# A change to a kernel

A Trainium2 kernel in raw Bass. Each change is traced through the code before it is run; then its result is given, and at the end why.

## The inputs

From the reference program:

~~~python
kernel_name = 'mk_rec_standalone_d1_rec_r8_511c1a'
~~~

The reference program's inputs, by name, type and shape:

~~~text
r_x_dense: float32 [512, 13]
r_x_sparse: int32 [512, 26]
L0_rec_emb_tables: float32 [26, 6250, 64]
L0_rec_w1: float32 [2002, 2002]
L0_rec_b1: float32 [2002]
L0_rec_w2: float32 [2002, 1]
L0_rec_b2: float32 [1]
~~~

## The kernel

This version passes the check below.

~~~python
from contextlib import ExitStack
import concourse.bass as bass
from concourse import mybir
ALU = mybir.AluOpType
ACT = mybir.ActivationFunctionType
AX = mybir.AxisListType
F32 = mybir.dt.float32
F32R = mybir.dt.float32r
I32 = mybir.dt.int32
U32 = mybir.dt.uint32
P = 128
BATCH, DENSE, FIELDS, VOCAB, K = 512, 13, 26, 6250, 64
PAIRS = FIELDS * (FIELDS - 1) // 2
HID = DENSE + FIELDS * K + PAIRS
BT = BATCH // P
Q = 32
WIDE = FIELDS // 4
LAST = WIDE
GROUPS_Z = WIDE + 1
ZT = FIELDS // 2
GROUP_TILES = [[2 * g, 2 * g + 1] for g in range(WIDE)] + [[ZT - 1]]
GROUP_GATHERS = [4] * WIDE + [2]
GROUP_ORDER = [LAST] + list(range(WIDE))
ARRIVALS = ([(bt, g) for g in GROUP_ORDER[:-2] for bt in (0, 1)] + [(bt, g) for bt in (0, 1) for g in GROUP_ORDER[-2:]]
            + [(bt, g) for g in GROUP_ORDER for bt in (2, 3)])
N_GATHERS = sum(GROUP_GATHERS[g] for _, g in ARRIVALS)
GROUP_OF = {t: g for g in range(GROUPS_Z) for t in GROUP_TILES[g]}
ROWS_G = FIELDS * FIELDS
HALF = FIELDS // 2
BLOCK_A = [9, 9, 7]
INNER = [n * HALF for n in BLOCK_A]
IT = len(BLOCK_A)
NT = ZT + IT
INNER_AT = [0, 0, DENSE]
ONES_AT = DENSE + INNER[-1]
KROWS = [P] * ZT + INNER[:-1] + [ONES_AT + 1]
INNER_TILES = list(range(ZT, NT))
CHUNKS = [[(0, 502), (502, 500)], [(1002, 500), (1502, 500)]]
HALF_AT = [0, 1002]
HALF_W = [1002, 1000]
CHUNK_COLS = [[slice(at - HALF_AT[h], at - HALF_AT[h] + width) for at, width in CHUNKS[h]] for h in (0, 1)]
HW = max(HALF_W)
BANK = 512
RAW = 5
HL = 7
ER = 5
PACE = 128
WARM = 25
EARLY = 2
AHEAD = 6
PATIENCE = 0.5
SOON = 4
GROUPS = P // 4
PER_BANK = 4
ROUNDS = GROUPS // PER_BANK
ORDER_Z = [t for g in GROUP_ORDER for t in GROUP_TILES[g]]
PIECES = ([("A", t, h) for g in GROUP_ORDER for h in (1, 0) for t in GROUP_TILES[g]]
          + [("A", t, h) for h in (0, 1) for t in INNER_TILES]
          + [("B1", t, 1) for t in ORDER_Z + INNER_TILES]
          + [("B2", t, 0) for t in ORDER_Z + INNER_TILES])
PIECE = {key: n for n, key in enumerate(PIECES)}
SLOT = {(0, 0, "all"): 0, (0, 1, "z"): 3, (1, 0, "all"): 1, (1, 1, "all"): 2, (0, 1, "inner"): 3,
        (2, 1, "z"): 0, (3, 1, "all"): 1, (2, 0, "all"): 2, (3, 0, "all"): 3, (2, 1, "inner"): 0}
AUX = {0: 3, 1: 3, 2: 0, 3: 0}
ET_PARTS = [(LAST, LAST + 1), (0, 2), (2, 4), (4, 5), (5, 6)]
GRAM_ROUNDS = ([((bt, rnd, rnd % 2),) for bt in (0, 1) for rnd in range(ROUNDS)]
               + [((2, rnd, 0), (3, rnd, 1)) for rnd in range(ROUNDS)])
HELD = [n for n, r in enumerate(GRAM_ROUNDS) if r[0][:2] >= (2, 1)]
GRAM_BACK = [max([m for m in range(n) if {x[2] for x in GRAM_ROUNDS[m]} & {x[2] for x in r}], default=None)
             for n, r in enumerate(GRAM_ROUNDS)]
def cell_of(bt, t, h):
    if (bt, h) in ((0, 1), (2, 1)):
        return (bt, h, "inner" if t >= ZT else "z")
    return (bt, h, "all")
def product(ph, t, h, bt):
    return ("product", PIECE[ph, t, h], bt)
def mixed(a, b, every=1):
    out, b = [], list(b)
    for n, item in enumerate(a):
        out.append(item)
        if b and n % every == every - 1:
            out.append(b.pop(0))
    return out + b
def make_todo():
    def a_group(g, bt):
        return [product("A", t, h, bt) for h in (1, 0) for t in GROUP_TILES[g]]
    def b_group(ph, h, g):
        return [product(ph, t, h, bt) for bt in (2, 3) for t in GROUP_TILES[g]]
    def inner(ph, h, bt):
        return [product(ph, t, h, bt) for t in INNER_TILES]
    def gram(bts):
        return [("gram", n) for n, r in enumerate(GRAM_ROUNDS) if {x[0] for x in r} == bts]
    todo = []
    for g in GROUP_ORDER[:-2]:
        todo += a_group(g, 0) + a_group(g, 1)
    (p4, p5), (q4, q5) = [[a_group(g, bt) for g in GROUP_ORDER[-2:]] for bt in (0, 1)]
    todo += p4 + p5[:3] + q4[:3] + p5[3:]
    todo += mixed(gram({0}), q4[3:])
    todo += q5 + gram({1})
    todo += inner("A", 0, 0) + inner("A", 1, 0) + inner("A", 0, 1) + inner("A", 1, 1)
    first = [b_group("B1", 1, g) for g in GROUP_ORDER[:2]]
    todo += [s for bt in (2, 3) for f in first for s in f if s[2] == bt]
    for g in GROUP_ORDER[2:5]:
        todo += b_group("B1", 1, g)
    todo += b_group("B2", 0, LAST) + b_group("B2", 0, 0) + b_group("B1", 1, 4) + b_group("B2", 0, 1)
    todo += b_group("B1", 1, 5)
    rest = [s for g in (2, 3, 4, 5) for s in b_group("B2", 0, g)]
    todo += mixed(rest[:9], gram({2, 3})) + rest[9:]
    todo += inner("B1", 1, 2) + inner("B1", 1, 3)
    todo += inner("B2", 0, 2) + inner("B2", 0, 3)
    return todo
def piece_of(step):
    return PIECES[step[1]]
def key_of(step):
    t = piece_of(step)[1]
    return (step[2], GROUP_OF[t] if t < ZT else None)
def cell_at(step):
    ph, t, h = piece_of(step)
    return cell_of(step[2], t, h)
def et_wide(part):
    return ET_PARTS[part][1] - ET_PARTS[part][0] > 1
def part_of(g):
    return next(p for p, (a, b) in enumerate(ET_PARTS) if a <= g < b)
PE_LEN = {"product": 1.38, "gram": 0.98}
ACT_LEN = {"hi": 1.05, "x24": 0.55, "x_hi": 0.43, "et": 0.43, "evac": 0.40, "park": 0.62}
DVE_LEN = {"lo": 0.70, "turn": 0.46, "x24": 0.60, "x_lo": 0.44, "et": 0.34, "evac": 0.40, "park": 0.70, "drain": 0.86}
HOP = 0.08
NEVER = 1.0e9
def length(engine, op):
    if op[0] == "et" and et_wide(op[2]):
        return 0.65 if engine == "act" else 0.46
    if op[0] in ("x_hi", "x_lo") and op[2] is None:
        return 0.78
    if op[0] == "drain" and op[1][2] == "inner":
        return 1.6
    return (ACT_LEN if engine == "act" else DVE_LEN)[op[0]]
def make_orders():
    todo = make_todo()
    pieces = []
    for s in todo:
        if s[0] == "product" and s[1] not in pieces:
            pieces.append(s[1])
    rank = {n: m for m, n in enumerate(pieces)}
    uses = {n: [s for s in todo if s[:2] == ("product", n)] for n in pieces}
    cells, keys = {}, {}
    for s in todo:
        if s[0] == "product":
            cells.setdefault(cell_at(s), []).append(s)
            keys.setdefault(key_of(s), []).append(s)
    rounds = [n for n in range(len(GRAM_ROUNDS))]
    bts_of = {n: [bt for bt, rnd, _ in GRAM_ROUNDS[n]] for n in rounds}
    starts_of = {n: [bt for bt, rnd, _ in GRAM_ROUNDS[n] if rnd == 0] for n in rounds}
    follower = {}
    for n in rounds:
        if GRAM_BACK[n] is not None:
            for m in range(n):
                if {x[2] for x in GRAM_ROUNDS[m]} & {x[2] for x in GRAM_ROUNDS[n]}:
                    follower.setdefault(m, n)
    order_of_cells = {}
    for s in todo:
        if s[0] == "product":
            c = cell_at(s)
            order_of_cells.setdefault(SLOT[c], [])
            if c not in order_of_cells[SLOT[c]]:
                order_of_cells[SLOT[c]].append(c)
    clock = {"act": 1.0, "dve": 4.4, "pe": 0.0}
    pool_at, queue_at = 3.6, 0.0
    done, ready = {}, {"act": {}, "dve": {}}
    orders = {"act": [], "dve": [], "pe": [], "sp": []}
    sp_events = []
    w_landed, x_landed, left = [], [], list(todo)
    next_hi = 0
    e_landed = []
    pe_done = {}
    def offer(engine, op, at):
        ready[engine][op] = at
    def load(m, at):
        nonlocal queue_at
        queue_at = max(at + 1.4, queue_at) + 2.1
        w_landed.append(queue_at)
        sp_events.append((at, ("load", m)))
    def gather():
        nonlocal pool_at
        while len(e_landed) < len(ARRIVALS):
            k = len(e_landed)
            if k >= ER:
                if ("turn", k - ER) not in done:
                    return
                pool_at = max(pool_at, done["turn", k - ER] + HOP)
            pool_at += (1.3 if k < 2 else 1.49) * GROUP_GATHERS[ARRIVALS[k][1]]
            e_landed.append(pool_at + 2.3)
    def all_done(things):
        if any(x not in done for x in things):
            return None
        return max([done[x] for x in things], default=0.0)
    def et_ops(bt, parts=range(len(ET_PARTS))):
        return [("et", bt, p, i, h) for p in parts for i in range(2 if ET_PARTS[p][0] == LAST else 4) for h in (0, 1)]
    def evac_ops(n, bt=None):
        return [("evac", n, u, s) for u, x in enumerate(GRAM_ROUNDS[n]) if bt in (None, x[0]) for s in range(4)]
    def gram_rounds(bt):
        return [n for n in rounds if bt in bts_of[n]]
    offered = set()
    def offer_once(engine, op, at):
        if (engine, op) not in offered:
            offered.add((engine, op))
            offer(engine, op, at)
    def update():
        nonlocal next_hi
        gather()
        while len(w_landed) < len(pieces):
            m = len(w_landed)
            if m < EARLY:
                load(m, 1.2)
            elif m < EARLY + 2:
                load(m, e_landed[m - EARLY])
            elif m < RAW:
                load(m, w_landed[-1] - 2.0)
            elif ("lo", m - RAW, 1) in done:
                load(m, done["lo", m - RAW, 1] + HOP)
            else:
                break
        while next_hi < len(w_landed):
            free = 0.0
            if next_hi >= HL:
                free = all_done([("p",) + s for s in uses[pieces[next_hi - HL]]])
                if free is None:
                    break
            offer_once("act", ("hi", next_hi), max(w_landed[next_hi], free + HOP))
            next_hi += 1
        for k, (bt, g) in enumerate(ARRIVALS[:len(e_landed)]):
            if ("turn", k) in done or (k and ("turn", k - 1) not in done):
                continue
            free = all_done(et_ops(bt - 2, [part_of(g)])) if bt >= 2 else 0.0
            if free is not None:
                offer_once("dve", ("turn", k), max(e_landed[k], free + HOP))
        for bt in range(BT):
            for part, (a, b) in enumerate(ET_PARTS):
                at = all_done([("x_lo", bt, g) for g in range(a, b)])
                free = all_done([("gram", n) for n in gram_rounds(bt - 2)]) if bt >= 2 else 0.0
                if at is not None and free is not None:
                    for op in et_ops(bt, [part]):
                        for engine in ("act", "dve"):
                            offer_once(engine, op, max(at, free + HOP))
            if bt < 2 or ("stored", bt - 2) in done:
                stored = done.get(("stored", bt - 2), 0.0)
                for n in gram_rounds(bt):
                    if ("gram", n) in done:
                        for op in evac_ops(n, bt):
                            for engine in ("act", "dve"):
                                offer_once(engine, op, max(done["gram", n], stored) + HOP)
            at = all_done([op for n in gram_rounds(bt) for op in evac_ops(n, bt)])
            if at is not None and ("stored", bt) not in done:
                done["stored", bt] = at + 3.2
                sp_events.append((at + HOP, ("bounce", bt)))
                offer_once("act", ("x_hi", bt, None), at + 6.1)
        for c, steps in cells.items():
            at = all_done([("p",) + s for s in steps])
            if at is None:
                continue
            if c[2] == "z":
                free = all_done([("drain", (0, 1, "inner"), q) for q in (0, 1)]) if c[0] == 2 else 0.0
                if free is not None:
                    offer_once("act", ("park", c[0]), max(at - 0.6, free + HOP))
                    offer_once("dve", ("park", c[0]), at + HOP)
            else:
                offer_once("dve", ("drain", c, 0), at - 0.6)
                if ("drain", c, 0) in done:
                    offer_once("dve", ("drain", c, 1), at + HOP)
    def pe_ready(s):
        if s[0] == "product":
            m = rank[s[1]]
            needs = [("x_lo",) + key_of(s), ("lo", m, 0)]
            if ("lo", m, 1) not in done:
                return None
            c = cell_at(s)
            row = order_of_cells[SLOT[c]]
            if not any(("p",) + x in done for x in cells[c]):
                if c[2] == "inner":
                    needs += [op for n in gram_rounds(1 if c[0] == 0 else 3) for op in evac_ops(n)]
                elif row.index(c):
                    before = row[row.index(c) - 1]
                    if before[2] == "z":
                        needs += [("park", before[0], e) for e in ("act", "dve")]
                    else:
                        needs += [("drain", before, q) for q in (0, 1)]
            at = all_done(needs)
            return None if at is None else max(at, done["lo", m, 1] - 0.65) + HOP
        n = s[1]
        needs = []
        if starts_of[n] == [0]:
            needs += [("park", 0, e) for e in ("act", "dve")]
        if starts_of[n] == [2, 3]:
            needs += [("park", 2, e) for e in ("act", "dve")]
        for bt in starts_of[n]:
            needs += et_ops(bt)
        for m in range(n):
            if follower.get(m) == n or m == GRAM_BACK[n]:
                needs += evac_ops(m)
        at = all_done(needs)
        return None if at is None else at + HOP
    def wanted(op):
        def step_at(steps, tail):
            at = clock["pe"]
            for s in left:
                if s in steps:
                    return at - tail
                at += PE_LEN[s[0]]
            return NEVER
        kind = op[0]
        if kind == "hi":
            return step_at(uses[pieces[op[1]]], 1.9)
        if kind == "lo":
            return step_at(uses[pieces[op[1]]], 0.75)
        if kind == "turn":
            bt, g = ARRIVALS[op[1]]
            return min(step_at(keys[bt, g], 2.6 if g == LAST else 1.5), e_landed[op[1]] + 5.0)
        if kind in ("x24", "x_hi", "x_lo"):
            key = (op[1], LAST) if kind == "x24" else op[1:]
            return step_at(keys[key], {"x24": 1.8, "x_hi": 1.0, "x_lo": 0.5}[kind])
        if kind == "et":
            rest = sum(o not in done for o in et_ops(op[1]))
            n = min(n for n in rounds if op[1] in starts_of[n])
            at = step_at([("gram", n)], 0.3 * rest)
            if op[1] < 2:
                later = [s for g in range(*ET_PARTS[op[2]]) for s in keys[op[1] + 2, g]]
                at = min(at, step_at(later, 2.5))
            return at
        if kind == "evac":
            n = op[1]
            at = NEVER
            if n in follower:
                at = step_at([("gram", follower[n])], 0.8)
            bt = GRAM_ROUNDS[n][op[2]][0]
            return min(at, step_at(keys[bt, None], 8.0))
        if kind == "park":
            return step_at([("gram", min(gram_rounds(op[1])))], 0.7)
        row = order_of_cells[SLOT[op[1]]]
        later = row[row.index(op[1]) + 1:]
        return step_at(cells[later[0]], 1.8) if later else NEVER
    def run(engine, op):
        begin = max(clock[engine], ready[engine].pop(op))
        other = "dve" if engine == "act" else "act"
        end = begin + length(engine, op)
        clock[engine] = end + 0.03
        orders[engine].append(op)
        kind = op[0]
        if kind in ("et", "evac"):
            ready[other].pop(op)
            done[op] = end
        elif kind == "x24":
            done[op + (engine,)] = end
            if op + (other,) in done:
                offer("act", ("x_hi", op[1], LAST), max(end, done[op + (other,)]) + HOP)
        elif kind == "park":
            done[op + (engine,)] = end
        elif kind == "turn":
            done[op] = end
            bt, g = ARRIVALS[op[1]]
            if g == LAST:
                offer("act", ("x24", bt), end + HOP)
                offer("dve", ("x24", bt), end + HOP)
            else:
                offer("act", ("x_hi", bt, g), end + HOP)
        elif kind == "x_hi":
            done[op] = end
            offer("dve", ("x_lo",) + op[1:], end + HOP)
        elif kind == "hi":
            done[op] = end
            for q in (0, 1):
                offer("dve", ("lo", op[1], q), end + HOP + 0.01 * q)
        else:
            done[op] = end
        update()
    update()
    while left or ready["act"] or ready["dve"]:
        engine = min(clock, key=lambda e: clock[e])
        others = min(clock[e] for e in clock if e != engine)
        if engine == "pe":
            near = []
            for s in left[:AHEAD]:
                near += [s] if s[0] != "gram" or all(x[0] != "gram" for x in near) else []
                if s[0] == "gram" and s[1] in HELD:
                    break
            can = [(at, n, s) for n, s in enumerate(near) if (at := pe_ready(s)) is not None]
            soon = [(n, at, s) for at, n, s in can if at <= clock["pe"] + (PATIENCE if n == 0 else 0.01)]
            if not soon:
                bump = min([at for at, n, s in can], default=NEVER)
                clock["pe"] = min(bump, max(others, clock["pe"]) + 0.02) if left else NEVER
                continue
            _, at, best = min(soon)
            clock["pe"] = max(clock["pe"], at)
            left.remove(best)
            orders["pe"].append(best)
            end = clock["pe"] + PE_LEN[best[0]]
            clock["pe"] = end
            if best[0] == "product":
                done[("p",) + best] = end
            else:
                done["gram", best[1]] = end
            update()
            continue
        can = [op for op, at in ready[engine].items() if at <= clock[engine] + 0.01]
        if not can:
            later = min(ready[engine].values(), default=NEVER)
            clock[engine] = min(max(later, clock[engine]), max(others, clock[engine]) + 0.02)
            continue
        run(engine, min(can, key=lambda op: (wanted(op), str(op))))
    orders["sp"] = [op for _, op in sorted(sp_events, key=lambda x: x[0])]
    return orders, pieces, clock
ORDERS, USED, _ = make_orders()
ACT_OPS, DVE_OPS, PE_OPS, SP_OPS = [ORDERS[e] for e in ("act", "dve", "pe", "sp")]
RANK = {n: m for m, n in enumerate(USED)}
PRODUCTS = [s for s in PE_OPS if s[0] == "product"]
CELLS = {}
for _k, _s in enumerate(PRODUCTS):
    CELLS.setdefault(cell_at(_s), []).append(_k)
FIRSTS = {ks[0] for ks in CELLS.values()}
RELEASE = {max(k for k, s in enumerate(PRODUCTS) if s[1] == n): n for n in USED}
RELEASED = [RELEASE[k] for k in sorted(RELEASE)]
CELL_ENDS = sorted(ks[-1] for ks in CELLS.values())
ENDED = [cell_at(PRODUCTS[k]) for k in CELL_ENDS]
OWN_ENDS = [k for k in CELL_ENDS if k not in RELEASE]
DRAINS = [op for op in DVE_OPS if op[0] == "drain"]
PARKED = [(0, 1, "z"), (2, 1, "z")]
X_HIS = [op[1:] for op in ACT_OPS if op[0] == "x_hi"]
X_LOS = [op[1:] for op in DVE_OPS if op[0] == "x_lo"]
ETS = {e: [op for op in ORDERS[e] if op[0] == "et"] for e in ("act", "dve")}
EVACS = {e: [op for op in ORDERS[e] if op[0] == "evac"] for e in ("act", "dve")}
def released_count(n):
    return RELEASED.index(n) + 1
def drained_count(cell):
    return max(k for k, op in enumerate(DRAINS) if op[1] == cell) + 1
def x_hi_count(bt, g):
    return X_HIS.index((bt, g)) + 1
def x_lo_count(bt, g):
    return X_LOS.index((bt, g)) + 1
def turned_count(bt, g):
    return ARRIVALS.index((bt, g)) + 1
def last_round(bt):
    return max(n for n, parts in enumerate(GRAM_ROUNDS) if bt in [x[0] for x in parts])
def et_count(engine, bt, parts):
    return max([k + 1 for k, op in enumerate(ETS[engine]) if op[1] == bt and op[2] in parts], default=0)
def evac_count(engine, rounds):
    return max([k + 1 for k, op in enumerate(EVACS[engine]) if op[1] in rounds], default=0)
def rounds_of(bt):
    return [n for n, parts in enumerate(GRAM_ROUNDS) if bt in [x[0] for x in parts]]
def rounds_ahead(n):
    return [m for m in range(n) if {x[2] for x in GRAM_ROUNDS[m]} & {x[2] for x in GRAM_ROUNDS[n]}]
def build(nc, dense_t, idx, base, emb, w1, w2, b2, out, gram_dram):
    with ExitStack() as ctx:
        def sb(name, shape, dt):
            return ctx.enter_context(nc.sbuf_tensor(name, shape, dt))
        def sem(name):
            return ctx.enter_context(nc.semaphore(name))
        x_idx = sb("x_idx", [P, N_GATHERS], I32)
        field_base = sb("field_base", [P, N_GATHERS], I32)
        wrap = sb("wrap", [P, N_GATHERS], F32)
        row_idx = sb("row_idx", [P, N_GATHERS], U32)
        ones = sb("ones", [P, P], F32)
        pace = sb("pace", [P, PACE], F32)
        warm = sb("warm", [P, 1], F32)
        E = sb("E", [P, ER, 4, K], F32)
        T = sb("T", [P, 2, WIDE, 2, P], F32)
        T6 = sb("T6", [P, 2, 2, 2, Q], F32)
        X24 = sb("X24", [P, 2, P], F32)
        ET = sb("ET", [P, GROUPS, 4, Q], F32)
        G = sb("G", [P, FIELDS, P], F32)
        x_in = sb("x_in", [P, BT, IT, P], F32)
        x_hi = sb("x_hi", [P, NT, BATCH], F32R)
        x_lo = sb("x_lo", [P, NT, BATCH], F32R)
        w_raw = sb("w_raw", [P, RAW, HW], F32)
        w_hi = sb("w_hi", [P, HL, HW], F32R)
        w_lo = sb("w_lo", [P, HL, HW], F32R)
        parked = sb("parked", [P, HALF_W[1]], F32)
        w2_all = sb("w2_all", [P, HID], F32)
        b2_all = sb("b2_all", [P, 1], F32)
        parts = sb("parts", [P, BT, 4], F32)
        logit = sb("logit", [P, BT], F32)
        result = sb("result", [P, BT], F32)
        slot = [ctx.enter_context(nc.psum_tensor(f"slot{n}", [P, 2 * BANK], F32)) for n in range(4)]
        idx_landed = sem("idx_landed")
        base_landed = sem("base_landed")
        idx_step = sem("idx_step")
        idx_ready = sem("idx_ready")
        consts_landed = sem("consts_landed")
        dense_landed = sem("dense_landed")
        ones_ready = sem("ones_ready")
        paced = sem("paced")
        table_ready = sem("table_ready")
        et_pad_ready = sem("et_pad_ready")
        ones_row_ready = sem("ones_row_ready")
        e_landed = [sem(f"e_landed{n}") for n in range(ER)]
        w_landed = [sem(f"w_landed{n}") for n in range(RAW)]
        turned = sem("turned")
        x24_by_act = sem("x24_by_act")
        x24_by_dve = sem("x24_by_dve")
        et_by_act = sem("et_by_act")
        et_by_dve = sem("et_by_dve")
        x_hi_ready = sem("x_hi_ready")
        x_split = sem("x_split")
        w_hi_ready = sem("w_hi_ready")
        w_split = sem("w_split")
        piece_done = sem("piece_done")
        half_done = sem("half_done")
        cell_done = sem("cell_done")
        parked_act = sem("parked_act")
        parked_dve = sem("parked_dve")
        summed = sem("summed")
        drained = sem("drained")
        gram_done = sem("gram_done")
        g_copied_act = sem("g_copied_act")
        g_copied_dve = sem("g_copied_dve")
        g_stored = sem("g_stored")
        x_in_landed = [sem(f"x_in_landed{bt}") for bt in range(BT)]
        logit_ready = sem("logit_ready")
        result_ready = sem("result_ready")
        out_stored = sem("out_stored")
        emb_rows = emb.rearrange("f v k -> (f v) k")
        def w_source(m):
            ph, t, h = PIECES[USED[m]]
            return w_raw[0:KROWS[t], m % RAW, 0:HALF_W[h]]
        def w_parts(m):
            ph, t, h = PIECES[USED[m]]
            return (w_hi[0:KROWS[t], m % HL, 0:HALF_W[h]], w_lo[0:KROWS[t], m % HL, 0:HALF_W[h]])
        def x_group(bt, g):
            b = slice(bt * P, (bt + 1) * P)
            if g == LAST:
                return X24[:, bt % 2, :], x_hi[:, ZT - 1, b], x_lo[:, ZT - 1, b]
            return T[:, bt % 2, g], x_hi[:, 2 * g:2 * g + 2, b], x_lo[:, 2 * g:2 * g + 2, b]
        INNER_PARTS = [(KROWS[ZT], slice(0, IT - 1)), (KROWS[NT - 1], slice(IT - 1, IT))]
        def x_inner_parts(bt, rows, tiles):
            b = slice(bt * P, (bt + 1) * P)
            return [x[0:rows, ZT + tiles.start:ZT + tiles.stop, b] for x in (x_hi, x_lo)]
        def x24_copy(bt, a, h):
            to = X24[64 * h:64 * h + 64, bt % 2, :].rearrange("k (j a s) -> k j a s", j=2, a=2)
            return to[:, :, a, :], T6[64 * a:64 * a + 64, bt % 2, :, h, :]
        def et_copy(bt, part, i, h):
            r = bt % 2
            a, b = ET_PARTS[part]
            to = ET[64 * r + Q * h:64 * r + Q * h + Q]
            if a == LAST:
                src = X24[64 * h + Q * i:64 * h + Q * i + Q, r, :].rearrange("k (j s) -> k j s", j=4)
                return to[:, :, :, 4 * WIDE + i].rearrange("k s j -> k j s"), src
            if b == a + 1:
                src = T[Q * i:Q * i + Q, r, a, h, :].rearrange("k (j s) -> k j s", j=4)
                return to[:, :, :, 4 * a + i].rearrange("k s j -> k j s"), src
            src = T[Q * i:Q * i + Q, r, a:b, h, :].rearrange("k g (j s) -> k g j s", j=4)
            at = to[:, :, :, 4 * a:4 * b].rearrange("k s j (g i) -> k g j s i", i=4)
            return at[:, :, :, :, i], src
        def gram_view(bt, s, bank):
            v = slot[AUX[bt]][Q * s:Q * s + FIELDS, bank * BANK:bank * BANK + PER_BANK * 4 * FIELDS]
            return v.rearrange("i (g s j) -> i j s g", g=PER_BANK, s=4)[:, :, s, :]
        def gram_place(r, s, rnd):
            return G[Q * r:Q * r + FIELDS, :, Q * s + PER_BANK * rnd:Q * s + PER_BANK * (rnd + 1)]
        def cell_end(k):
            if k in RELEASE:
                return piece_done, released_count(RELEASE[k])
            return cell_done, OWN_ENDS.index(k) + 1
        block = ctx.enter_context(nc.Block())
        @block.sync
        def _(sp):
            sp.dma_start(x_idx[:], idx).then_inc(idx_landed, 16)
            for op in SP_OPS:
                if op[0] == "load":
                    m = op[1]
                    ph, t, h = PIECES[USED[m]]
                    if EARLY <= m < EARLY + 2:
                        sp.wait_ge(e_landed[m - EARLY], 16 * GROUP_GATHERS[ARRIVALS[m - EARLY][1]])
                    if m >= RAW:
                        sp.wait_ge(w_split, 2 * (m - RAW + 1))
                    sp.dma_start(w_source(m), w1[t, 0:KROWS[t], HALF_AT[h]:HALF_AT[h] + HALF_W[h]])\
                      .then_inc(w_landed[m % RAW], 16)
                if op == ("load", HL + RAW):
                    sp.dma_start(w2_all[:], w2.rearrange("n o -> (o n)").partition_broadcast(P))\
                      .then_inc(consts_landed, 16)
                    sp.dma_start(b2_all[:], b2.partition_broadcast(P)).then_inc(consts_landed, 16)
                if op[0] == "bounce":
                    bt = op[1]
                    r = bt % 2
                    sp.wait_ge(g_copied_act, evac_count("act", rounds_of(bt)))
                    sp.wait_ge(g_copied_dve, evac_count("dve", rounds_of(bt)))
                    sp.dma_start(gram_dram[bt].rearrange("(i j) b -> i j b", i=FIELDS), G[Q * r:Q * r + FIELDS])\
                      .then_inc(g_stored, 16)
                    sp.wait_ge(g_stored, 16 * (bt + 1))
                    if bt == 0:
                        sp.wait_ge(ones_row_ready, 1)
                    a0 = 0
                    for m, n in enumerate(BLOCK_A):
                        flat = gram_dram[bt, (FIELDS + 1) * a0:(FIELDS + 1) * (a0 + n), :]
                        sp.dma_start(x_in[INNER_AT[m]:INNER_AT[m] + INNER[m], bt, m, :],
                                     flat.rearrange("(a d) b -> a d b", a=n)[:, 1:1 + HALF, :])\
                          .then_inc(x_in_landed[bt], 16)
                        a0 += n
            sp.wait_ge(result_ready, 1)
            sp.dma_start(out.rearrange("(p t) o -> p (t o)", t=BT), result[:]).then_inc(out_stored, 16)
            sp.wait_ge(out_stored, 16)
        @block.gpsimd
        def _(pool):
            nc.gpsimd.memset(ones[:], 1.0).then_inc(ones_ready, 1)
            nc.gpsimd.memset(ET[:, :, :, FIELDS:Q], 0.0).then_inc(et_pad_ready, 1)
            pool.wait_ge(idx_ready, 1)
            at = 0
            for k, (bt, g) in enumerate(ARRIVALS):
                if k >= ER:
                    pool.wait_ge(turned, k - ER + 1)
                for j in range(GROUP_GATHERS[g]):
                    nc.gpsimd.indirect_dma_start(
                        out=E[:, k % ER, j, :], out_offset=None, in_=emb_rows,
                        in_offset=bass.IndirectOffsetOnAxis(ap=row_idx[:, at:at + 1], axis=0))\
                      .then_inc(e_landed[k % ER], 16)
                    at += 1
                    if at == SOON:
                        pool.wait_ge(idx_ready, 2)
                    if at > SOON:
                        nc.gpsimd.memset(pace[:], 0.0).then_inc(paced, 1)
                        pool.wait_ge(paced, at - SOON)
        @block.scalar
        def _(act):
            act.dma_start(field_base[:], base).then_inc(base_landed, 16)
            act.dma_start(x_in[0:DENSE, :, IT - 1, :], dense_t).then_inc(dense_landed, 16)
            act.wait_ge(ones_ready, 1)
            nc.scalar.activation(warm[:], ones[:, 0:1], ACT.Sigmoid).then_inc(table_ready, 1)
            for op in ACT_OPS:
                if op[0] == "hi":
                    m = op[1]
                    act.wait_ge(w_landed[m % RAW], 16 * (m // RAW + 1))
                    if m >= HL:
                        act.wait_ge(piece_done, released_count(USED[m - HL]))
                    nc.scalar.copy(w_parts(m)[0], w_source(m)).then_inc(w_hi_ready, 1)
                if op[0] == "x24":
                    bt = op[1]
                    act.wait_ge(turned, turned_count(bt, LAST))
                    if bt >= 2:
                        act.wait_ge(et_by_dve, et_count("dve", bt - 2, [part_of(LAST)]))
                    for a in range(2):
                        last = nc.scalar.copy(*x24_copy(bt, a, 0))
                    last.then_inc(x24_by_act, 1)
                if op[0] == "x_hi":
                    bt, g = op[1:]
                    if g is None:
                        act.wait_ge(x_in_landed[bt], 16 * IT)
                        if bt == 0:
                            act.wait_ge(dense_landed, 16)
                            act.wait_ge(ones_row_ready, 1)
                        for rows, tiles in INNER_PARTS:
                            last = nc.scalar.copy(x_inner_parts(bt, rows, tiles)[0], x_in[0:rows, bt, tiles, :])
                        last.then_inc(x_hi_ready, 1)
                    else:
                        if g == LAST:
                            act.wait_ge(x24_by_act, bt + 1)
                            act.wait_ge(x24_by_dve, bt + 1)
                        else:
                            act.wait_ge(turned, turned_count(bt, g))
                        src, hi, lo = x_group(bt, g)
                        nc.scalar.copy(hi, src).then_inc(x_hi_ready, 1)
                if op[0] == "et":
                    bt, part, i, h = op[1:]
                    if bt >= 2:
                        act.wait_ge(gram_done, last_round(bt - 2) + 1)
                    nc.scalar.copy(*et_copy(bt, part, i, h)).then_inc(et_by_act, 1)
                if op[0] == "park":
                    act.wait_ge(half_done, ENDED.index((op[1], 1, "z")) + 1)
                    if op[1] == 2:
                        act.wait_ge(drained, drained_count((0, 1, "inner")))
                    nc.scalar.copy(parked[:, 0:500], slot[SLOT[op[1], 1, "z"]][:, 0:500]).then_inc(parked_act, 1)
                if op[0] == "evac":
                    n, u, s = op[1:]
                    bt, rnd, b = GRAM_ROUNDS[n][u]
                    act.wait_ge(gram_done, n + 1)
                    if bt >= 2 and rnd == 0:
                        act.wait_ge(g_stored, 16 * (bt - 1))
                    nc.scalar.copy(gram_place(bt % 2, s, rnd), gram_view(bt, s, b)).then_inc(g_copied_act, 1)
            act.wait_ge(logit_ready, 1)
            act.wait_ge(consts_landed, 32)
            nc.scalar.activation(result[:], logit[:], ACT.Sigmoid, bias=b2_all[:, 0:1]).then_inc(result_ready, 1)
        @block.vector
        def _(dve):
            dve.wait_ge(idx_landed, 16)
            for n, c in enumerate((slice(0, SOON), slice(SOON, N_GATHERS))):
                nc.vector.tensor_scalar(wrap[:, c], x_idx[:, c], 0.0, float(VOCAB), ALU.is_lt, ALU.mult)\
                  .then_inc(idx_step, 1)
                dve.wait_ge(idx_step, 2 * n + 1)
                nc.vector.scalar_tensor_tensor(out=wrap[:, c], in0=x_idx[:, c], scalar=float(VOCAB - 1), in1=wrap[:, c],
                                               op0=ALU.min, op1=ALU.add).then_inc(idx_step, 1)
                dve.wait_ge(idx_step, 2 * n + 2)
                if n == 0:
                    dve.wait_ge(base_landed, 16)
                nc.vector.scalar_tensor_tensor(out=row_idx[:, c], in0=wrap[:, c], scalar=0.0, in1=field_base[:, c],
                                               op0=ALU.max, op1=ALU.add).then_inc(idx_ready, 1)
            nc.vector.memset(x_in[96:ONES_AT + 1, :, IT - 1, :], 1.0).then_inc(ones_row_ready, 1)
            landed = [0] * ER
            for op in DVE_OPS:
                if op[0] == "lo":
                    m, q = op[1:]
                    if q == 0:
                        dve.wait_ge(w_hi_ready, m + 1)
                    hi, lo = w_parts(m)
                    cols = CHUNK_COLS[PIECES[USED[m]][2]][q]
                    nc.vector.tensor_tensor(lo[:, cols], w_source(m)[:, cols], hi[:, cols].bitcast(F32), ALU.subtract)\
                      .then_inc(w_split, 1)
                if op[0] == "turn":
                    k = op[1]
                    bt, g = ARRIVALS[k]
                    landed[k % ER] += 16 * GROUP_GATHERS[g]
                    dve.wait_ge(e_landed[k % ER], landed[k % ER])
                    if bt >= 2 and g == LAST:
                        dve.wait_ge(x24_by_act, bt - 1)
                    elif bt >= 2:
                        dve.wait_ge(et_by_act, et_count("act", bt - 2, [part_of(g)]))
                    if g == LAST:
                        src = E[:, k % ER, 0:2, :].rearrange("p j (h c) -> p j h c", h=2)
                        nc.vector.transpose(T6[:, bt % 2], src).then_inc(turned, 1)
                    else:
                        src = E[:, k % ER].rearrange("p j (h c) -> p j h c", h=2)
                        to = T[:, bt % 2, g].rearrange("p h (j s) -> p j h s", j=4)
                        nc.vector.transpose(to, src).then_inc(turned, 1)
                if op[0] == "x24":
                    bt = op[1]
                    dve.wait_ge(turned, turned_count(bt, LAST))
                    if bt >= 2:
                        dve.wait_ge(et_by_act, et_count("act", bt - 2, [part_of(LAST)]))
                    for a in range(2):
                        last = nc.vector.tensor_copy(*x24_copy(bt, a, 1))
                    last.then_inc(x24_by_dve, 1)
                if op[0] == "x_lo":
                    bt, g = op[1:]
                    dve.wait_ge(x_hi_ready, x_hi_count(bt, g))
                    if g is None:
                        for rows, tiles in INNER_PARTS:
                            hi, lo = x_inner_parts(bt, rows, tiles)
                            last = nc.vector.tensor_tensor(lo, x_in[0:rows, bt, tiles, :], hi.bitcast(F32), ALU.subtract)
                        last.then_inc(x_split, 1)
                    else:
                        src, hi, lo = x_group(bt, g)
                        nc.vector.tensor_tensor(lo, src, hi.bitcast(F32), ALU.subtract).then_inc(x_split, 1)
                if op[0] == "et":
                    bt, part, i, h = op[1:]
                    if bt >= 2:
                        dve.wait_ge(gram_done, last_round(bt - 2) + 1)
                    nc.vector.tensor_copy(*et_copy(bt, part, i, h)).then_inc(et_by_dve, 1)
                if op[0] == "park":
                    sem_end, count = cell_end(CELL_ENDS[ENDED.index((op[1], 1, "z"))])
                    dve.wait_ge(sem_end, count)
                    nc.vector.tensor_copy(parked[:, 500:1000], slot[SLOT[op[1], 1, "z"]][:, BANK:BANK + 500])\
                      .then_inc(parked_dve, 1)
                if op[0] == "evac":
                    n, u, s = op[1:]
                    bt, rnd, b = GRAM_ROUNDS[n][u]
                    dve.wait_ge(gram_done, n + 1)
                    if bt >= 2 and rnd == 0:
                        dve.wait_ge(g_stored, 16 * (bt - 1))
                    nc.vector.tensor_copy(gram_place(bt % 2, s, rnd), gram_view(bt, s, b)).then_inc(g_copied_dve, 1)
                if op[0] == "drain":
                    cell, q = op[1:]
                    bt, h, part = cell
                    c = ENDED.index(cell)
                    at, width = CHUNKS[h][q]
                    if op == DRAINS[0]:
                        dve.wait_ge(consts_landed, 32)
                    if q == 0:
                        dve.wait_ge(half_done, c + 1)
                    else:
                        sem_end, count = cell_end(CELL_ENDS[c])
                        dve.wait_ge(sem_end, count)
                    acc = slot[SLOT[cell]][:, q * BANK:q * BANK + width]
                    if part == "inner":
                        n = PARKED.index((bt, h, "z"))
                        dve.wait_ge(parked_act, n + 1)
                        nc.vector.tensor_tensor(acc, acc, parked[:, q * 500:q * 500 + 500], ALU.add).then_inc(summed, 1)
                        dve.wait_ge(summed, 2 * n + q + 1)
                    nc.vector.scalar_tensor_tensor(
                        out=acc, in0=acc, scalar=0.0, in1=w2_all[:, at:at + width], op0=ALU.max,
                        op1=ALU.mult, accum_out=parts[:, bt, 2 * h + q:2 * h + q + 1]).then_inc(drained, 1)
            dve.wait_ge(drained, len(DRAINS))
            nc.vector.tensor_reduce(logit[:], parts[:], AX.X, ALU.add).then_inc(logit_ready, 1)
        @block.tensor
        def _(pe):
            pe.wait_ge(ones_ready, 1)
            for n in range(WARM):
                nc.tensor.matmul(slot[0][:, 0:P], ones[:], ones[:], start=True, stop=True)
            used = {}
            k = 0
            for step in PE_OPS:
                if step[0] == "gram":
                    n = step[1]
                    starts = [bt for bt, rnd, _ in GRAM_ROUNDS[n] if rnd == 0]
                    if n == 0:
                        pe.wait_ge(et_pad_ready, 1)
                    if starts and starts[0] in (0, 2):
                        pe.wait_ge(parked_act, starts[0] // 2 + 1)
                        pe.wait_ge(parked_dve, starts[0] // 2 + 1)
                    if rounds_ahead(n):
                        pe.wait_ge(g_copied_act, evac_count("act", rounds_ahead(n)))
                        pe.wait_ge(g_copied_dve, evac_count("dve", rounds_ahead(n)))
                    for bt in starts:
                        pe.wait_ge(et_by_act, et_count("act", bt, range(len(ET_PARTS))))
                        pe.wait_ge(et_by_dve, et_count("dve", bt, range(len(ET_PARTS))))
                    for q in range(PER_BANK):
                        for bt, rnd, b in GRAM_ROUNDS[n]:
                            r = bt % 2
                            e = ET[64 * r:64 * r + 64, PER_BANK * rnd + q]
                            at = BANK * b + q * 4 * FIELDS
                            last = nc.tensor.matmul(slot[AUX[bt]][:, at:at + 4 * FIELDS], e.rearrange("k s f -> k (s f)"),
                                                    e[:, :, 0:FIELDS], start=True, stop=True)
                    last.then_inc(gram_done, 1)
                if step[0] == "product":
                    n, bt = step[1:]
                    ph, t, h = PIECES[n]
                    cell = cell_at(step)
                    s = SLOT[cell]
                    pe.wait_ge(x_split, x_lo_count(*key_of(step)))
                    first, end = k in FIRSTS, k in CELL_ENDS
                    if first:
                        if cell[2] == "inner":
                            pe.wait_ge(g_copied_act, evac_count("act", rounds_of(1 if bt == 0 else 3)))
                            pe.wait_ge(g_copied_dve, evac_count("dve", rounds_of(1 if bt == 0 else 3)))
                        elif s in used and used[s] in PARKED:
                            pe.wait_ge(parked_act, PARKED.index(used[s]) + 1)
                            pe.wait_ge(parked_dve, PARKED.index(used[s]) + 1)
                        elif s in used:
                            pe.wait_ge(drained, drained_count(used[s]))
                        used[s] = cell
                    hi, lo = w_parts(RANK[n])
                    xh = x_hi[0:KROWS[t], t, bt * P:(bt + 1) * P]
                    xl = x_lo[0:KROWS[t], t, bt * P:(bt + 1) * P]
                    for q, cols in enumerate(CHUNK_COLS[h]):
                        pe.wait_ge(w_split, 2 * RANK[n] + q + 1)
                        for m, (x, w) in enumerate(((xh, hi), (xh, lo), (xl, hi))):
                            last = nc.tensor.matmul(slot[s][:, q * BANK:q * BANK + CHUNKS[h][q][1]], x, w[:, cols],
                                                    start=(first and m == 0), stop=(end and m == 2))
                        if q == 0 and end:
                            last.then_inc(half_done, 1)
                    if k in RELEASE:
                        last.then_inc(piece_done, 1)
                    elif end:
                        last.then_inc(cell_done, 1)
                    k += 1
def kernel(r_x_dense, r_x_sparse, L0_rec_emb_tables, L0_rec_w1, L0_rec_b1, L0_rec_w2, L0_rec_b2):
    import numpy as np
    import concourse.bacc as bacc
    from concourse.bass_utils import run_bass_kernel_spmd
    cols, base = [], []
    for bt, g in ARRIVALS:
        for j in range(GROUP_GATHERS[g]):
            rows, fields = [], []
            for i in range(4):
                if g == LAST:
                    rows.append(4 * (Q * (2 * j + i // 2) + np.arange(Q)) + bt)
                    fields.append(np.full(Q, 4 * WIDE + i % 2))
                else:
                    rows.append(4 * (Q * j + np.arange(Q)) + bt)
                    fields.append(np.full(Q, 4 * g + i))
            rows, fields = np.concatenate(rows), np.concatenate(fields)
            cols.append(r_x_sparse[rows, fields])
            base.append(fields * VOCAB)
    idx = np.ascontiguousarray(np.stack(cols, axis=1))
    base = np.ascontiguousarray(np.stack(base, axis=1).astype(np.int32))
    dense_t = np.ascontiguousarray(r_x_dense.reshape(P, BT, DENSE).transpose(2, 1, 0))
    triu = {}
    for i in range(FIELDS):
        for j in range(i + 1, FIELDS):
            triu[i, j] = DENSE + FIELDS * K + len(triu)
    w_rows = np.zeros((NT, P), np.int64)
    for g in range(WIDE):
        for h in range(2):
            for i in range(4):
                w_rows[2 * g + h, Q * i:Q * i + Q] = DENSE + (4 * g + i) * K + Q * h + np.arange(Q)
    for h in range(2):
        for i in range(2):
            at = 64 * h + Q * i
            w_rows[ZT - 1, at:at + Q] = DENSE + (4 * WIDE + i) * K + Q * h + np.arange(Q)
    w_rows[NT - 1, 0:DENSE] = np.arange(DENSE)
    a0 = 0
    for m, n in enumerate(BLOCK_A):
        for a in range(n):
            for d in range(HALF):
                i, j = divmod((FIELDS + 1) * (a0 + a) + d + 1, FIELDS)
                w_rows[ZT + m, INNER_AT[m] + a * HALF + d] = triu[min(i, j), max(i, j)]
        a0 += n
    w_rows[NT - 1, ONES_AT] = HID
    w_tiles = np.ascontiguousarray(np.concatenate([L0_rec_w1, L0_rec_b1[None, :]], axis=0)[w_rows])
    arrays = {
        "dense_t": dense_t, "idx": idx, "base": base, "emb": np.ascontiguousarray(L0_rec_emb_tables),
        "w1": w_tiles, "w2": np.ascontiguousarray(L0_rec_w2), "b2": np.ascontiguousarray(L0_rec_b2),
    }
    nc = bacc.Bacc("TRN2", target_bir_lowering=False, num_devices=1)
    args = [nc.dram_tensor(name, a.shape, mybir.dt.from_np(a.dtype), kind="ExternalInput").ap()
            for name, a in arrays.items()]
    out = nc.dram_tensor("out", (BATCH, 1), F32, kind="ExternalOutput").ap()
    gram_dram = nc.dram_tensor("gram_dram", (BT, ROWS_G, P), F32, kind="Internal").ap()
    build(nc, *args, out, gram_dram)
    return run_bass_kernel_spmd(nc, [arrays], core_ids=[0]).results[0]["out"]
~~~

## The check

Each version is built for the chip and then run in the instruction-level simulator with its race detector on. The run must end, and the outputs must be finite and agree with the reference within bounds. A version can fail by a data race, a semaphore race, a deadlock, NaN or inf, wrong values, a read of memory that it has not written, or a refusal by the build. The simulator fills memory that was never written with NaN and refuses most reads of bytes that still belong to an earlier tile.

## Change 1, to the kernel above

~~~diff
--- before.py
+++ after.py
@@ -52,6 +52,7 @@
 SOON = 4
 GROUPS = P // 4
 PER_BANK = 4
+SPARE = PER_BANK * 4 * FIELDS
 ROUNDS = GROUPS // PER_BANK
 ORDER_Z = [t for g in GROUP_ORDER for t in GROUP_TILES[g]]
 PIECES = ([("A", t, h) for g in GROUP_ORDER for h in (1, 0) for t in GROUP_TILES[g]]
@@ -552,6 +553,8 @@
             return v.rearrange("i (g s j) -> i j s g", g=PER_BANK, s=4)[:, :, s, :]
         def gram_place(r, s, rnd):
             return G[Q * r:Q * r + FIELDS, :, Q * s + PER_BANK * rnd:Q * s + PER_BANK * (rnd + 1)]
+        def x_last(n, bt):
+            return GRAM_ROUNDS[n][-1][0] == bt
         def cell_end(k):
             if k in RELEASE:
                 return piece_done, released_count(RELEASE[k])
@@ -802,7 +805,12 @@
                             at = BANK * b + q * 4 * FIELDS
                             last = nc.tensor.matmul(slot[AUX[bt]][:, at:at + 4 * FIELDS], e.rearrange("k s f -> k (s f)"),
                                                     e[:, :, 0:FIELDS], start=True, stop=True)
-                    last.then_inc(gram_done, 1)
+                            if q == PER_BANK - 1 and x_last(n, bt):
+                                last.then_inc(gram_done, 1)
+                            if len(GRAM_ROUNDS[n]) == 1:
+                                other = ones[64 * (1 - r):64 * (1 - r) + 64]
+                                nc.tensor.matmul(slot[AUX[bt]][:, BANK * (1 - b) + SPARE:BANK * (2 - b)], other,
+                                                 other[:, 0:BANK - SPARE], start=True, stop=True)
                 if step[0] == "product":
                     n, bt = step[1:]
                     ph, t, h = PIECES[n]
~~~

### Trace

1. The hunks in order.
 - `SPARE = PER_BANK * 4 * FIELDS` is a new constant: 4·4·26 = 416.
 - `x_last(n, bt)` is a helper that tests the last entry of `GRAM_ROUNDS[n]`.
 - The gram step of PE: `gram_done` now increments inside the q loop. For rounds with one part, an extra matmul reads `ones` and writes bank `1 - b` of `slot[AUX[bt]]`, columns 416 up.

2. Semaphore `gram_done`. The old line incremented once, on the last matmul of a round. For a single-part round, `x_last` is true for its only bt, so the increment falls at q = 3 only. For the paired rounds ((2, rnd, 0), (3, rnd, 1)), it is true only for bt 3 at q = 3, which is the same last matmul as before. The count stays one per round, 24 in all. The extra result is not assigned to `last`, so the increment stays on the main matmul. Counts close here.

3. Shapes and operands. For bt 0, r = 0, so `other` is `ones[64:128]`, 64 rows by 128 columns; for bt 1 it is `ones[0:64]`. The moving operand is `other[:, 0:96]`. With b = 0 the output is columns 512+416 = 928 to 1024; with b = 1 it is 416 to 512. That is 128 partitions by 96 fp32 inside one bank. Both operands share start partition 64 or 0 and are F32. The memset of `ones` precedes all of this through `pe.wait_ge(ones_ready, 1)`. Nothing here is out of bounds or unwritten.

4. Does the extra write destroy live values? Slot 3 earlier holds cell (0,1,"z"), 500 columns per bank, so columns 416 to 499 matter. Round 0 waits on `parked_act` and `parked_dve` at 1, so both halves have been copied out. The main gram matmuls use columns 0 to 415 of a bank (at = q·104, last end 416), and `gram_view` reads exactly those. The cell (0,1,"inner") opens with `start=True` after the evacuations of bt 1, and follows the extras in PE order. Each gram matmul itself has `start=True, stop=True`, so a cleared written-bit in the neighbour bank spoils no partial sum. Values come out unchanged byte by byte.

5. Who else touches bank `1 - b` while the extra runs? `GRAM_ROUNDS` gives bt 0 rounds 0 to 7 with b = 0, 1, 0, 1 and so on, then bt 1 rounds 8 to 15 likewise, all in slot 3. Round 0: main in bank 0, extra in bank 1, whose park has been waited for. Its fourth extra comes after `gram_done`, yet the evacuations of round 0 read bank 0, so this pair is separate.

6. Round 1: main in bank 1, extra in bank 0. Evacuations of round 0 run after `act.wait_ge(gram_done, n + 1)` with value 1, and the DVE equivalent, reading bank 0, partitions 32s to 32s+25. Does round 1 wait for them? `rounds_ahead(1)` holds only earlier rounds with bank index 1, which is an empty set, so no `g_copied` wait is made. The `et` waits apply only at a round that starts a bt. Thus the extra in bank 0 over all 128 partitions has no order against the round 0 evacuations on ACT and DVE.

7. A middle trip: round 4, b = 0, waits for evacuations of rounds 0 and 2, both bank 0. Its extras write bank 1, where round 3 is being evacuated; no count requires round 3. The last: round 15, b = 1, waits through round 13, while its extras write bank 0 with round 14 being read. Fifteen of sixteen rounds therefore carry the exposure. Intervening products in `PE_OPS` give delay but no semaphore covering those evacuations.

8. Do disjoint columns excuse it? The Trainium skill's PSUM page states that two engines on one bank and quadrant collide even at different addresses, PE write against ACT or DVE read included, and that hardware does not arbitrate. The extra's four quadrants include each evacuated quadrant. Columns 416 to 511 against 0 to 415 of the same 2 KiB bank is that case.

9. A second exposure: the last extra of round 0 writes bank 1 from the row tile at 64, and round 1's first main matmul writes bank 1 from the row tile at 0. The same PSUM page warns that different row tiles need synchronization on one bank; none is issued between them.

10. Deadlock is not introduced, since no wait was added and counts agree. Wrong values do not follow from the bytes. The forecast is a PSUM bank conflict, first possible between round 1's extra matmul and round 0's evacuation; the remaining doubt is whether the detector tracks banks or only bytes.

Verdict before the run: it fails with a data race (chance of passing: 17 in 100).

### Result

The version failed with a data race.

~~~text
PsumBankConflict: PSUM bank conflict (core 0): PE WRITE(slot3) and the earlier PE WRITE(slot3) both use PSUM bank 6, partitions 0-31, and nothing orders them: the earlier instruction is PE instruction #329 and engine PE is only synchronized with PE instructions through #297. PSUM collision: two Tensor Engine matmuls from different row tiles (stationary operands at SBUF partitions 64 and 0, tiling mode 64x128) write the same PSUM bank quadrant (partitions 0-127 and 0-127) without ordering. The PE array runs different row tiles of one tiling mode concurrently; on trn2 this is NRT error 1004 (PSUM_COLLISION) at 4 or more fp32 columns per matmul and silently wrong sums at 1-2 columns.
Prior Instruction I-2410 :  PE Matmult out=[dt.float32@slot3_set+416:[[1024, 128], [1, 96]]] in=[dt.float32@ones_set+8192:[[128, 64], [1, 96]], dt.float32@ones_set+8192:[[128, 64], [1, 128]]] start_tensor_calc=True stop_tensor_calc=True tile_size=(64, 128) tile_position=(64, 0) 
Current Instruction I-2413 :  PE Matmult wait:S[g_copied_dve]>=2 out=[dt.float32@slot3_set:[[1024, 128], [1, 104]]] in=[dt.float32@ET_set+1024:[[4096, 64], [32, 4], [1, 26]], dt.float32@ET_set+1024:[[4096, 64], [1, 128]]] start_tensor_calc=True stop_tensor_calc=True tile_size=(64, 128) tile_position=(0, 0) 
~~~

## Trying a fix

Steps 6 and 9 found it. `slot3_set+416` is round 1's extra (#329, tile 64) and `ET_set+1024` opens round 2 (tile 0), both bank 6; `g_copied_dve` >= 2 covers only round 0. Each round must await all earlier evacuations, `gram_done` must cover its last extra, and the planner must match.

~~~diff
--- before.py
+++ after.py
@@ -68,6 +68,5 @@
                + [((2, rnd, 0), (3, rnd, 1)) for rnd in range(ROUNDS)])
 HELD = [n for n, r in enumerate(GRAM_ROUNDS) if r[0][:2] >= (2, 1)]
-GRAM_BACK = [max([m for m in range(n) if {x[2] for x in GRAM_ROUNDS[m]} & {x[2] for x in r}], default=None)
-             for n, r in enumerate(GRAM_ROUNDS)]
+GRAM_BACK = [n - 1 if n else None for n in range(len(GRAM_ROUNDS))]
 def cell_of(bt, t, h):
     if (bt, h) in ((0, 1), (2, 1)):
@@ -156,6 +155,5 @@
         if GRAM_BACK[n] is not None:
             for m in range(n):
-                if {x[2] for x in GRAM_ROUNDS[m]} & {x[2] for x in GRAM_ROUNDS[n]}:
-                    follower.setdefault(m, n)
+                follower.setdefault(m, n)
     order_of_cells = {}
     for s in todo:
@@ -447,5 +445,5 @@
     return [n for n, parts in enumerate(GRAM_ROUNDS) if bt in [x[0] for x in parts]]
 def rounds_ahead(n):
-    return [m for m in range(n) if {x[2] for x in GRAM_ROUNDS[m]} & {x[2] for x in GRAM_ROUNDS[n]}]
+    return list(range(n))
 def build(nc, dense_t, idx, base, emb, w1, w2, b2, out, gram_dram):
     with ExitStack() as ctx:
@@ -806,10 +804,10 @@
                             last = nc.tensor.matmul(slot[AUX[bt]][:, at:at + 4 * FIELDS], e.rearrange("k s f -> k (s f)"),
                                                     e[:, :, 0:FIELDS], start=True, stop=True)
+                            if len(GRAM_ROUNDS[n]) == 1:
+                                other = ones[64 * (1 - r):64 * (1 - r) + 64]
+                                last = nc.tensor.matmul(slot[AUX[bt]][:, BANK * (1 - b) + SPARE:BANK * (2 - b)], other,
+                                                        other[:, 0:BANK - SPARE], start=True, stop=True)
                             if q == PER_BANK - 1 and x_last(n, bt):
                                 last.then_inc(gram_done, 1)
-                            if len(GRAM_ROUNDS[n]) == 1:
-                                other = ones[64 * (1 - r):64 * (1 - r) + 64]
-                                nc.tensor.matmul(slot[AUX[bt]][:, BANK * (1 - b) + SPARE:BANK * (2 - b)], other,
-                                                 other[:, 0:BANK - SPARE], start=True, stop=True)
                 if step[0] == "product":
                     n, bt = step[1:]
~~~

The last extra now raises `gram_done`, the evacuations wait for it, and the next round waits for those evacuations. That orders both banks between row tiles and against ACT and DVE. The count stays one per round. The planner applies the same dependency, so its orders should admit the added waits without deadlock. The remaining risk is the changed order of all engines, which could expose a hazard that the former order covered. Chance of passing: 85 in 100.

The patched version passed the check.

The run confirms that the patched version passes; it was not run on a chip. The patch cures the fault and keeps the extra matmuls. It gives up the overlap of a single-part round's gram matmuls with the previous round's evacuations. The planner hunks had no run of their own, so their need is not proven. "Steps 6 and 9 found it" is too broad: only step 9 concerns two row tiles; step 6's evacuation pair was not reported. "Each round must await all earlier evacuations" is stricter than the reported pair asks: for that pair, any semaphore wait in round 2 that covers round 1's last extra would order the two writes. The evacuation waits also guard the pairs of step 6.

## Why change 1 failed

The rule comes from the message and the Trainium skill's PSUM page: different row tiles may not write one bank concurrently, and queue order does not separate them. Before the change, a gram write waited for the copies of all earlier rounds in its bank, which had waited for the last matmul's `gram_done`. A chip could be harmed too: the message gives error 1004 at 4 or more columns.

The trace in hindsight. The verdict was right, but the main cause named, round 1's extra against round 0's evacuation in steps 6 to 8 and 10, is not the reported pair. Step 9 found the reported kind.

Step 9 named another pair: "round 1's first main matmul writes bank 1". The run reports round 2's first matmul in bank 0. `mixed(gram({0}), q4[3:])` lists one product between rounds 0 and 1, and the waits of the products that PE runs between rounds 0 and 1 likely order the pair of step 9.

Step 6 rests on the unprinted `PE_OPS`, `ACT_OPS` and `DVE_OPS`; indirect ordering is not excluded. Step 7 has the same gap: its "no semaphore covering those evacuations" and its fifteen rounds are not shown, because the products between rounds wait on `x_split` and `w_split`, which may follow evacuations in those orders.

The patched version orders the evacuation pairs as well, so its pass does not show whether they were exposed. The doubt in step 10 is settled for PE pairs: columns 416 to 511 and 0 to 103 share no byte, yet the check reported them.

To carry over. When a matmul is added that writes a PSUM bank from another row tile, find the matmuls of other row tiles of the same tiling mode before and after it that write the same bank and quadrant, and check that a semaphore wait or an explicit drain orders each pair. TensorE queue order does not suffice for such a pair.
